# A change to a kernel

A Trainium2 kernel in raw Bass for eight cores. Each change is traced through the code before it is run; then its result is given, and at the end why.

## The inputs

From the reference program:

~~~python
kernel_name = 'mk_seq_preln_d1_jaxref_1024_ed2715'
def setup_inputs(seed: int = 0):
    np.random.seed(seed)
    _w = jnp.asarray
    def _L0_attn_setup():
        import jax, jax.numpy as jnp
        import numpy as np
        B, S, E, H = (2, 2048, 1024, 16)
        D = E // H
        key = jax.random.key(seed)
        ks = jax.random.split(key, 8)
        hidden_states = jax.random.normal(ks[0], (B, S, E), dtype=jnp.float32)
        Wq = jax.random.normal(ks[1], (E, E), dtype=jnp.float32) * 0.02
        Wk = jax.random.normal(ks[2], (E, E), dtype=jnp.float32) * 0.02
        Wv = jax.random.normal(ks[3], (E, E), dtype=jnp.float32) * 0.02
        bq = jnp.zeros((E,), jnp.float32)
        bk = jnp.zeros((E,), jnp.float32)
        bv = jnp.zeros((E,), jnp.float32)
        eye = jnp.eye(E, dtype=jnp.float32)
        Wfq = eye + jax.random.normal(ks[4], (E, E), dtype=jnp.float32) * 0.02
        Wfk = eye + jax.random.normal(ks[5], (E, E), dtype=jnp.float32) * 0.02
        bfq = jnp.zeros((E,), jnp.float32)
        bfk = jnp.zeros((E,), jnp.float32)
        return dict(hidden_states=hidden_states, Wq=Wq, bq=bq, Wk=Wk, bk=bk, Wv=Wv, bv=bv, Wfq=Wfq, bfq=bfq, Wfk=Wfk, bfk=bfk)
    _L0_attn_in = _L0_attn_setup()
    def _L0_ffn_setup():
        import jax, jax.numpy as jnp
        import numpy as np
        HIDDEN = 1024
        INNER = 4096
        def _weight_quant(w):
            scale = 1.0 / jnp.clip(jnp.mean(jnp.abs(w)), 1e-05)
            wq = jnp.clip(jnp.round(w * scale), -1.0, 1.0) / scale
            return w + jax.lax.stop_gradient(wq - w)
        def _act_quant(x):
            scale = 127.0 / jnp.clip(jnp.max(jnp.abs(x), axis=-1, keepdims=True), 1e-05)
            xq = jnp.clip(jnp.round(x * scale), -128.0, 127.0) / scale
            return x + jax.lax.stop_gradient(xq - x)
        def _bitlinear(x, w):
            return jnp.einsum('bsi,oi->bso', _act_quant(x), _weight_quant(w))
        key = jax.random.key(seed)
        k0, k1, k2, k3 = jax.random.split(key, 4)
        x = jax.random.normal(k0, (4, 2048, HIDDEN), dtype=jnp.float32)
        w_gate = jax.random.normal(k1, (INNER, HIDDEN), dtype=jnp.float32) / np.sqrt(HIDDEN)
        w_up = jax.random.normal(k2, (INNER, HIDDEN), dtype=jnp.float32) / np.sqrt(HIDDEN)
        w_down = jax.random.normal(k3, (HIDDEN, INNER), dtype=jnp.float32) / np.sqrt(INNER)
        return {'x': x, 'w_gate': w_gate, 'w_up': w_up, 'w_down': w_down}
    _L0_ffn_in = _L0_ffn_setup()
    _d = {
        "L0_attn_hidden_states": _L0_attn_in["hidden_states"],
        "L0_attn_Wq": _L0_attn_in["Wq"],
        "L0_attn_bq": _L0_attn_in["bq"],
        "L0_attn_Wk": _L0_attn_in["Wk"],
        "L0_attn_bk": _L0_attn_in["bk"],
        "L0_attn_Wv": _L0_attn_in["Wv"],
        "L0_attn_bv": _L0_attn_in["bv"],
        "L0_attn_Wfq": _L0_attn_in["Wfq"],
        "L0_attn_bfq": _L0_attn_in["bfq"],
        "L0_attn_Wfk": _L0_attn_in["Wfk"],
        "L0_attn_bfk": _L0_attn_in["bfk"],
        "L0_ffn_w_gate": _L0_ffn_in["w_gate"],
        "L0_ffn_w_up": _L0_ffn_in["w_up"],
        "L0_ffn_w_down": _L0_ffn_in["w_down"],
    }
    _x0 = _d["L0_attn_hidden_states"]
    _d["L0_attn_hidden_states"] = jax.random.normal(jax.random.fold_in(jax.random.key(seed), 1), (4, 4096, 1024), dtype=_x0.dtype)
    del _x0
    return _d
~~~

## The kernel

This version passes the check below. Parts that the changes do not touch are left out, as marked.

~~~python
import numpy as np
import ml_dtypes
import concourse.bass as bass
import concourse.mybir as mybir
from concourse.bass_utils import run_bass_kernel_spmd
from contextlib import ExitStack
F32 = mybir.dt.float32
F16 = mybir.dt.float16
BF16 = mybir.dt.bfloat16
I32 = mybir.dt.int32
F8 = mybir.dt.float8e4
AX = mybir.AxisListType.X
ALU = mybir.AluOpType
ACTF = mybir.ActivationFunctionType
bfd = ml_dtypes.bfloat16
D = 1024
CH = D // 128
DI = 4096
NPAIR = 8
PSTR = 130
EPS = 1e-5
TQ = 16
TKV = 32
NQ = TQ * 128
ROUND32 = 12582912.0
ROUND16 = 1536.0
DEFER = 5
NE = 8
NWST = 4
NWF = 3
NP1 = 10
NRET = 3
NPRE = 3
LAG = 3
NXF = 6
class Queue:
    def __init__(self, e, sems):
        self.e, self.sems, self.met, self.held, self.n = e, sems, {}, None, 0
    def wait_ge(self, name, value):
        if value <= self.met.get(name, 0):
            return
        self.met[name] = value
        if self.held:
            self.e.wait_ge(*self.held)
        self.held = (self.sems[name], value)
    def put(self, inst, done=None, by=1):
        if self.held:
            inst.wait_op(self.held[0], self.held[1], "sem-ge")
            self.held = None
        if done:
            inst.then_inc(self.sems[done], by)
        return inst
    def tick(self, inst, own):
        self.put(inst, own)
        self.n += 1
        return self.n
    def after(self, own, n):
        self.wait_ge(own, n)
SEMS = """
ids b8 bfk bfq bv dX0 dX1 dX2 dX3 dF4 dF5
dS0 dS1 dS2 dS3 dS4 dS5 dS6 dS7 dW0 dW1 dW2 dW3
dR013 dR014 dR015 dR113 dR114 dR115 dE0 dE1 dE2 dE3 dE4 dL0 dL1
dH0 dH1 dG0 dG1 dY0 dY1 dY2 dY3 dY4 dY5
XT V CK BK K KV Q CQ MN ctx AT G U down
dve memset mv XH XTe VRv CKv castv TK MK TQ MQ rz CQe BKe brep msum mean scale
deq kvsv rden cm x2 mv2 xc r2 mxr f2 sgu aqT h hmx hs hc y
act r r2a VRa CKa casta EK VE VC EQ unit kvsa aq16 silu hq
xb usc hr
""".split()
def build_nc():
    nc = bass.Bass("TRN2", target_bir_lowering=False,
                   dynamic_dma_scratch_size=1024)
    def ext(name, shape, dt=F32):
        return nc.dram_tensor(name, shape, dt, kind="ExternalInput")
    x_own, x_oth = ext("x_own", [NQ, D]), ext("x_oth", [NQ, D])
    w_in = {n: ext(n, [D, D]) for n in ("wk", "wfkT", "wvT", "wq", "wfqT")}
    bk8, bq8 = ext("bk8", [128, CH]), ext("bq8", [128, CH])
    b_in = {n: ext(n, [D]) for n in ("bfk", "bfq", "bv")}
    wg_in, wu_in = ext("wgT", [D, DI]), ext("wuT", [D, DI])
    wd_in = ext("wdT", [DI, D])
    id_b, id_h = ext("id_b", [128, 128], BF16), ext("id_h", [128, 128], F16)
    y_out = nc.dram_tensor("y", [NQ, D], F32, kind="ExternalOutput")
    s_eq = nc.dram_tensor("s_eq", [TQ * D, 128], BF16, kind="Internal")
    s_hq = nc.dram_tensor("s_hq", [2 * DI, 128], BF16, kind="Internal")
    top = [1152]
    def region(size):
        top[0] += size
        assert top[0] <= 229344, top[0]
        return top[0] - size
    def sb(name, n, dt, off):
        return nc.alloc_sbuf_tensor_at(name, [128, n], dt, offset=off)
    rSM = region(4352)
    rWG, rWU, rWC = region(32768), region(32768), region(32768)
    rWV, rXR, rLG = region(16384), region(16384), region(8192)
    rXT, rXH, rVS = region(16384), region(6144), region(4160)
    rBB, rKV, rTM = region(8192), region(2112), region(4096)
    rBV, rEL, rWS = region(4096), region(2048), region(8192 * NWST)
    rHQ = region(4096)
    rJK = rSM + 2304
    identb = sb("identb", 128, BF16, rSM)
    identh = sb("identh", 128, F16, rSM + 256)
    ones = sb("ones", 128, F32, rSM + 512)
    b8 = sb("b8", 2 * CH, F32, rSM + 1024)
    cst = sb("cst", 8, F32, rSM + 1088)
    absc = sb("absc", 48, F32, rSM + 1152)
    msum = sb("msum", 16, F32, rSM + 1344)
    bnst = sb("bnst", 4 * 12, F32, rSM + 1408)
    mv = sb("mv", 4 * 2, F32, rSM + 1600)
    rr = sb("rr", 4, F32, rSM + 1632)
    nm = sb("nm", 8, F32, rSM + 1664)
    zk = sb("zk", 2, F32, rSM + 1696)
    rz = sb("rz", 2, F32, rSM + 1728)
    ks = sb("ks", 8, F32, rSM + 1760)
    rden = sb("rden", 16, F32, rSM + 1792)
    bn2 = sb("bn2", 12, F32, rSM + 1856)
    mv2 = sb("mv2", 2, F32, rSM + 1920)
    l2 = sb("l2", 16, F32, rSM + 1952)
    hmx = sb("hmx", 8, F32, rSM + 2016)
    hsc = sb("hsc", 32, F32, rSM + 2176)
    nw = sb("nw", 2, F32, rSM + 2112)
    lnv = sb("lnv", 4, F32, rSM + 2144)
    wnat = sb("wnat", CH * D, BF16, rWG)
    wfT = sb("wfT", CH * D, BF16, rWG + 16384)
    wg8 = sb("wg8", CH * DI, F8, rWG)
    stage = sb("stage", 8 * D, F32, rWU)
    wu8 = sb("wu8", CH * DI, F8, rWU)
    wcq = sb("wcq", CH * D, BF16, rWC)
    wck = sb("wck", CH * D, BF16, rWC + 16384)
    wd8 = sb("wd8", 32 * D, F8, rWC)
    wv = sb("wv", CH * D, BF16, rWV)
    vra = sb("vra", 4 * D, F32, rWC)
    vrb = [sb(f"vrb{k}", D, F32, o) for k, o in enumerate(
        [rLG + 4096, rBV, rTM, rBB + 4096])]
    hmid = sb("hmid", DI, F32, rWV)
    xr = sb("xr", 4 * D, F32, rXR)
    lg = sb("lg", 2 * D, F32, rLG)
    hqs = sb("hqs", DI, BF16, rLG)
    xTs = [sb(f"xT{k}", D, BF16, o) for k, o in enumerate(
        [rXT, rXT + 2048, rXT + 4096, rXT + 6144, rXT + 8192, rXT + 10240,
         rHQ, rHQ + 2048])]
    eqs = [sb(f"eq{k}", D, BF16, o) for k, o in enumerate(
        [rHQ, rXT + 10240, rXT + 12288, rXT + 14336, rHQ + 2048])]
    NEQ = len(eqs)
    brep = sb("brep", 2 * CH * 128, BF16, rXT + 12288)
    silu = sb("silu", 2 * 512, F32, rXT + 8192)
    hqTa = sb("hqTa", DI, BF16, rXT)
    hqTb = sb("hqTb", DI, BF16, rBB)
    hqTc = sb("hqTc", 2 * D, BF16, rXT + 12288)
    hqTd = sb("hqTd", 2 * D, BF16, rHQ)
    xh = sb("xh", D, BF16, rXH)
    ek = sb("ek", 2 * D, BF16, rXH + 2048)
    aqT = sb("aqT", 2 * D, BF16, rXH)
    aq16 = sb("aq16", D, F16, rXH + 4096)
    vst = sb("vst", 2 * NPAIR * PSTR, BF16, rVS)
    eld = [sb("eld0", D, BF16, rEL), sb("eld1", D, BF16, rVS)]
    bkc = sb("bkc", D, F32, rBB)
    bqc = sb("bqc", D, F32, rBB + 4096)
    kvs = sb("kvs", NPAIR * PSTR, BF16, rKV)
    bvb = sb("bvb", D, F32, rBV)
    tmp = sb("tmp", D, F32, rTM)
    wst = sb("wst", NWST * 2048, F32, rWS)
    keep = [sb("keep0", 4 * 2048, F32, rWG), sb("keep1", 4 * 2048, F32, rWU)]
    junk = sb("junk", 2048, F8, rJK)
    xr2 = sb("xr2", 2 * D, F32, rWS + 8192 * (NWST - 1))
    def hqT_at(t, c):
        if t % 3 < 2:
            b = (hqTa, hqTb)[t % 3]
        else:
            b, c = (hqTc, hqTd)[c // 16], c % 16
        return b, c * 128
    def xf(t, a=0, b=D):
        s = t % NXF
        r = xr if s < 4 else xr2
        s = s % 4
        return r[:, s * D + a:s * D + b]
    def xT_of(i):
        return xTs[i if i < NE else (i - NE) % 5]
    def vraw(i):
        return vra[:, i * D:(i + 1) * D] if i < 4 else vrb[i - 4][...]
    st = ExitStack()
    ps = st.enter_context(nc.psum_tensor("ps", [128, 4096], F32))
    S = {n: st.enter_context(nc.semaphore(n)) for n in SEMS}
    AB = [ps[:, 0:1024], ps[:, 1024:2048]]
    G = [ps[:, 0:512], ps[:, 512:1024]]
    U = [ps[:, 1024:1536], ps[:, 1536:2048]]
    T = ps[:, 2048:2560]
    Tb, Th = T.bitcast(BF16), T.bitcast(F16)
    KB = [ps[:, 2560:3072], ps[:, 3072:3584], ps[:, 3584:4096]]
    def bank4(i):
        return ps[:, 1024 * i:1024 * i + 512].bitcast(BF16)
    wnat3 = wnat[...].rearrange("p (j d) -> p j d", d=D)
    def rows(name, j, dst):
        return (name, j, w_in[name].ap()[j * 128:(j + 1) * 128, :],
                lambda s: s, dst[:, j * D:(j + 1) * D])
    def block(b, h):
        return ("wk", 2 * b + h,
                w_in["wk"].ap()[h * 512:(h + 1) * 512,
                                b * 256:(b + 1) * 256]
                .rearrange("(j p) c -> p j c", p=128),
                lambda s: s.rearrange("p (j c) -> p j c", c=256),
                wnat3[:, 4 * h:4 * h + 4, b * 256:(b + 1) * 256])
    pieces = [rows("wvT", j, wv) for j in range(CH)]
    pieces += [rows("wfkT", j, wfT) for j in range(CH)]
    pieces += [block(b, h) for b in range(4) for h in range(2)]
    for j in range(CH):
        pieces += [rows("wq", j, wnat), rows("wfqT", j, wfT)]
    NC = len(pieces)
    NV = 24
    piece_no = {(c[0], c[1]): n for n, c in enumerate(pieces)}
    EARLY = (NV, NV + 1, NV + 2, NV + 4)
    def slot_of(n):
        return stage[:, (n % 8) * D:(n % 8 + 1) * D]
    def on_dve(n):
        return n >= 8 and (n % 2 == 0 if n < NV else n % 4 != 3)
    cast_at = {}
    for n in range(NC):
        k = "castv" if on_dve(n) else "casta"
        cast_at[n] = (k, 1 + sum(1 for m in range(n) if on_dve(m) == on_dve(n)))
    def cast_of(name, j):
        return cast_at[piece_no[name, j]]
    WI = [wg_in, wu_in, wd_in]
    def unit_src(w, u):
        if w < 2:
            c, h = u // 2, u % 2
            return WI[w].ap()[c * 128:(c + 1) * 128, h * 2048:(h + 1) * 2048]
        return wd_in.ap()[u * 256:(u + 1) * 256, :].rearrange(
            "(c p) i -> p c i", p=128)
    def unit_dst(w, u):
        return (wg8, wu8, wd8)[w][:, u * 2048:(u + 1) * 2048]
    kept = list(range(16 - NRET, 16))
    rest = list(range(16 - NRET))
    units = [(1, 1, u) for u in rest + kept] + [(1, 0, u) for u in rest]
    units += [(2, 1, u) for u in kept] + [(1, 0, u) for u in kept]
    own = [(2, 1, u) for u in rest] + [(2, 0, u) for u in kept + rest]
    for u in range(NP1):
        own[4 * u + 3:4 * u + 3] = [(1, 2, u)]
    units += own
    NA = len(units)
    units += [(1, 2, u) for u in range(NP1, 16)] + [(2, 2, u) for u in range(16)]
    unit_no = {k: n for n, k in enumerate(units)}
    NU = len(units)
    cq_slot = {5 + m: m for m in range(9)}
    slot_q = {i: i - TQ for i in range(TQ, TKV - DEFER)}
    late_q = list(range(TQ - DEFER, TQ))
    slot_len = [4 + (4 if i >= NE else 0) +
                (4 if i in cq_slot or TQ <= i < TKV - DEFER else 0)
                for i in range(TKV - 2)]
    slot_units = {i: [] for i in range(TKV)}
    for n in range(NPRE, NA):
        want = sum(slot_len[:4]) + (n + 1 - NPRE) * sum(slot_len[4:]) / (
            NA - NPRE)
        slot_units[next(i for i in range(TKV - 2) if sum(
            slot_len[:i + 1]) >= want - 1e-6)].append(n)
    slot_of_unit = {n: i for i, l in slot_units.items() for n in l}
    mean_at = {slot_of_unit[unit_no[1, w, 15]] + 2: w for w in range(2)}
    ffn_units = {}
    n1 = NA
    for t, at_oc in enumerate([(1, 2, 3, 4, 5, 6), (2, 3, 4, 6, 7),
                               (2, 3, 4, 5, 6, 7), (2, 3, 4, 5, 6)]):
        ffn_units[t] = {oc: n1 + k for k, oc in enumerate(at_oc)}
        n1 += len(at_oc)
    assert n1 == NU
    wslot_of, k = [], 0
    for n, (p_, w, u) in enumerate(units):
        if w < 2 and u in kept:
            wslot_of.append(None)
        else:
            if n == NA:
                k = 0
            wslot_of.append(k % (NWST if n < NA else NWF))
            k += 1
    prev_in_slot, loaded = {}, {}
    for n, s in enumerate(wslot_of):
        if s is None:
# ... lines 275 to 284 left out
    def wslot(n):
        s = wslot_of[n]
        if s is None:
            k = units[n][2] - 16 + NRET
            return keep[units[n][1]][:, k * 2048:(k + 1) * 2048]
        return wst[:, s * 2048:(s + 1) * 2048]
    def start_unit(q, n):
        p_, w, u = units[n]
        dst = wslot(n)
        if w == 2:
            dst = dst.rearrange("p (c i) -> p c i", i=D)
        if wslot_of[n] is None:
            if w == 0:
                q.wait_ge("CQ", 9)
            else:
                q.wait_ge(*cast_at[NC - 1])
                q.wait_ge(*cast_at[NC - 2])
        elif prev_in_slot[n] is not None:
            q.wait_ge("unit", prev_in_slot[n] + 1)
        q.put(q.e.dma_start(dst, unit_src(w, u)), loaded[n][0], 16)
# ... lines 305 to 320 left out
    bank_of["Q", late_q[3]], bank_of["Q", late_q[4]] = 0, 1
    def raw_done(i):
        return ("VRv", 1) if i == 2 else ("VRa", i + 1 if i < 2 else i)
    def cke_done(m):
        return ("CKv" if m % 2 == 0 else "CKa", m // 2 + 1)
    def x_done(i):
        return f"dX{i % 4}", 16 * (i // 4 + 1)
    def x2in_done(t):
        s = t % NXF
        return ((f"dX{s}", 16 * (8 + t // NXF + 1)) if s < 4 else
                (f"dF{s}", 16 * (t // NXF + 1)))
    def y_done(t):
        return f"dY{t % NXF}", 16 * (t // NXF + 1)
    def eqs_done(t):
        return f"dE{t % NEQ}", 16 * (t // NEQ + 1)
    def eld_done(t):
        return f"dL{t % 2}", 16 * (t // 2 + 1)
    def ctx_bank(t, part):
        return KB[part] if t <= LAG + 1 else (KB[0], T, KB[0])[part]
    lg1 = lg[:, D:2 * D]
    lq_at = {t: lg1 for t in range(TQ - DEFER + 1)}
    lq_at[late_q[1]] = lg[:, 0:D]
    lq_at[late_q[2]] = hmid[:, 2 * D:3 * D]
    lq_at[late_q[3]] = lg1
    lq_at[late_q[4]] = hmid[:, 3 * D:4 * D]
    def xsrc(i):
        t, src = (i, x_oth) if i < TQ else (i - TQ, x_own)
        return src.ap()[t * 128:(t + 1) * 128, :]
    def tensor(e):
        pe = Queue(e, S)
        free = [raw_done(0), raw_done(1)]
        t_free = [raw_done(2)]
        def product(key, lhs, rhs, freed):
            b = bank_of[key]
            pe.wait_ge(*free[b])
            free[b] = freed
            for h in range(2):
                for c in range(CH):
                    pe.put(e.matmul(AB[b][:, 512 * h:512 * h + 512], lhs(c),
                                    rhs[:, c * D + 512 * h:c * D + 512 * h + 512],
                                    start=(c == 0), stop=(c == CH - 1)),
                           key[0] if h == 1 and c == CH - 1 else None)
        def x_lhs(i):
            x = xT_of(i)
            return lambda c: x[:, c * 128:c * 128 + 128]
        def col_lhs(m):
            return lambda c: wnat[:, c * D + m * 128:c * D + m * 128 + 128]
        def brep_lhs(k):
            return lambda c: brep[:, k * D + c * 128:k * D + c * 128 + 128]
        def transposes(i, out):
            pe.wait_ge("XH", i + 1)
            pe.wait_ge("ids", 32)
            for c in range(CH):
                pe.put(e.transpose(out[:, c * 128:(c + 1) * 128],
                                   xh[:, c * 128:(c + 1) * 128], identb[...]),
                       "XT" if c == CH - 1 else None)
        def v4(i, j):
            pe.wait_ge("XTe", i + 1)
            pe.wait_ge(*cast_of("wvT", j))
            for h in range(2):
                pe.put(e.matmul(
                    ps[:, 1024 * i + 512 * h:1024 * i + 512 * h + 512],
                    xT_of(i)[:, j * 128:j * 128 + 128],
                    wv[:, j * D + 512 * h:j * D + 512 * h + 512],
                    start=(j == 0), stop=(j == CH - 1)),
                    "V" if h == 1 and j == CH - 1 else None)
        def xt(i):
            pe.wait_ge(*t_free[0])
            transposes(i, Tb)
            t_free[0] = ("XTe", i + 1)
        def kv(i):
            s = i % 2
            pe.wait_ge("VRv", 1)
            pe.wait_ge(*raw_done(3))
            pe.wait_ge("VC", i + 1)
            for pr in range(NPAIR):
                pe.put(e.matmul(
                    KB[pr // 3][:, PSTR * (pr % 3):PSTR * (pr % 3) + 129],
                    ek[:, s * D + pr * 128:s * D + pr * 128 + 128],
                    vst[:, s * 1040 + pr * PSTR:s * 1040 + pr * PSTR + 129],
                    start=(i == 0 and pr % 3 == 0),
                    stop=(i == TKV - 1 and pr in (2, 5, 7))),
                    "KV" if pr == NPAIR - 1 else None)
        def k_(i):
            pe.wait_ge("XTe", i + 1)
            pe.wait_ge(*cke_done(7))
            pe.wait_ge(*cke_done(6))
            product(("K", i), x_lhs(i), wck, ("TK", i + 1))
        def v_(i):
            pe.wait_ge("XTe", i + 1)
            product(("V", i), x_lhs(i), wv,
                    raw_done(i) if i < NE else ("VC", i + 1))
        def q_(t):
            pe.wait_ge("CQe", 8)
            product(("Q", t), x_lhs(TQ + t), wcq, ("TQ", t + 1))
        def mean(w):
            pe.wait_ge("msum", order_of_scale[w])
            pe.wait_ge(*t_free[0])
            pe.put(e.matmul(T[:, 0:1], ones[...], msum[:, w:w + 1], start=True,
                            stop=True), "MN")
            t_free[0] = ("mean", order_of_scale[w])
        x_in = [9.9, 12.9, 16.3, 21.1]
        w_in_at = [9.8, 11.4, 14.6, 16.2, 19.4, 21.0, 22.6, 24.2]
        order4 = [(x_in[i] - 1.4, i, -1) for i in range(4)]
        order4 += [(max(x_in[i], w_in_at[j]), i, j) for i in range(4)
                   for j in range(CH)]
        for _, i, j in sorted(order4):
            if j < 0:
                transposes(i, bank4(i))
            else:
                v4(i, j)
        xt(4)
        for i in range(4, NE):
            if i + 1 < NE:
                xt(i + 1)
            v_(i)
        for m in range(CH):
            for j in (7, 6):
                pe.wait_ge(*cast_of("wfkT", j))
            for j in (2 * (m // 2), 2 * (m // 2) + 1):
                pe.wait_ge(*cast_of("wk", j))
            product(("CK", m), col_lhs(m), wfT, cke_done(m))
        pe.wait_ge("brep", 1)
        pe.wait_ge(*free[bank_of["BK"]])
        for h in range(2):
            for c in range(CH):
                pe.put(e.matmul(AB[bank_of["BK"]][:, 512 * h:512 * h + 512],
                                brep_lhs(0)(c),
                                wfT[:, c * D + 512 * h:c * D + 512 * h + 512],
                                start=(c == 0), stop=(c == CH - 1)),
                       "BK" if h == 1 and c == CH - 1 else None)
        free[bank_of["BK"]] = ("BKe", 1)
        k_(0)
        k_(1)
        for i in range(TKV):
            if i == NE:
                kv(i - 1)
            if i >= NE:
                v_(i)
            if i in slot_q:
                q_(slot_q[i])
            if i in cq_slot:
                m = cq_slot[i]
                if m < 8:
                    pe.wait_ge(*cast_of("wq", 7))
                    pe.wait_ge(*cast_of("wfqT", 7))
                else:
                    pe.wait_ge("brep", 2)
                product(("CQ", m), col_lhs(m) if m < 8 else brep_lhs(1), wfT,
                        ("CQe", m + 1))
            if i in mean_at:
                mean(mean_at[i])
            if i == TKV - 1:
                q_(late_q[0])
            elif i:
                k_(i + 1)
            if i >= NE:
                kv(i)
            elif i:
                kv(i - 1)
            if NE <= i + 2 < TKV:
                xt(i + 2)
        q_(late_q[1])
        def ctx(t, part, bank):
            prs = range(3 * part, min(3 * part + 3, NPAIR))
            pe.wait_ge("kvsv", 1)
            pe.wait_ge("kvsa", 1)
            pe.wait_ge(*eld_done(t))
            for k, pr in enumerate(prs):
                pe.put(e.matmul(
                    bank[:, PSTR * k:PSTR * k + PSTR],
                    eld[t % 2][:, pr * 128:pr * 128 + 128],
                    kvs[:, pr * PSTR:pr * PSTR + PSTR],
                    start=(k == 0), stop=(pr in (2, 5, 7))),
                    "ctx" if pr in (2, 5, 7) else None)
        def aq_transposes(t):
            pe.wait_ge(*t_free[0])
            pe.wait_ge("aq16", t + 1)
            for c in range(CH):
                pe.put(e.transpose(Th[:, c * 128:(c + 1) * 128],
                                   aq16[:, c * 128:(c + 1) * 128], identh[...]),
                       "AT" if c == CH - 1 else None)
            t_free[0] = ("aqT", t + 1)
        def down(t, h):
            if t:
                pe.wait_ge("y", 2 * (t - 1) + h + 1)
            else:
                pe.wait_ge("cm", 3 * (LAG + 1) + 2 + h)
            for c in range(32):
                b, o = hqT_at(t, c)
                pe.wait_ge(f"dG{c // 16}", 16 * (t + 1))
                pe.wait_ge("unit", unit_no[2, 2, c // 2] + 1)
                pe.put(e.matmul(
                    KB[1 + h], b[:, o:o + 128],
                    wd8[:, c * D + 512 * h:c * D + 512 * h + 512],
                    start=(c == 0), stop=(c == 31)),
                    "down" if c == 31 else None)
        def half(t, oc, out, w8, done):
            a = aqT[:, (t % 2) * D:(t % 2 + 1) * D]
            for c in range(CH):
                pe.put(e.matmul(
                    out, a[:, c * 128:c * 128 + 128],
                    w8[:, c * DI + 512 * oc:c * DI + 512 * oc + 512],
                    start=(c == 0), stop=(c == CH - 1)),
                    done if c == CH - 1 else None)
        for p in range(3):
            ctx(0, p, KB[p])
        q_(late_q[2])
        q_(late_q[3])
        q_(late_q[4])
        aq_transposes(0)
        for t in range(TQ):
            if 0 < t <= LAG:
                pe.wait_ge("cm", 3 * t + 3)
                for k in range(3):
                    ctx(t + 1, k, KB[k])
            for oc in range(8):
                b = oc % 2
                k = 8 * t + oc
                if k < 2:
                    pe.wait_ge("TQ", late_q[3] + 1)
                else:
                    pe.wait_ge("silu", k - 1)
                pe.wait_ge("aqT", t + 1)
                pe.wait_ge("unit", last_w + 1)
                half(t, oc, G[b], wg8, "G")
                if k < 2:
                    pe.wait_ge("TQ", late_q[4] + 1)
                else:
                    pe.wait_ge("h", k - 1)
                half(t, oc, U[b], wu8, "U")
                if t == 1 and oc == 1:
                    mean(2)
                if oc == 0 and (t == 0 or LAG < t < TQ - 1):
                    pe.wait_ge("cm", 3 * t + 3)
                    ctx(t + 1, 0, KB[0])
                    if t == 0:
                        ctx(t + 1, 1, KB[1])
                        ctx(t + 1, 2, KB[2])
                    else:
                        pe.wait_ge(*t_free[0])
                        ctx(t + 1, 1, T)
                        t_free[0] = ("cm", 3 * (t + 1) + 2)
                if LAG < t < TQ - 1 and oc == 1:
                    pe.wait_ge("cm", 3 * (t + 1) + 1)
                    ctx(t + 1, 2, KB[0])
                if t + 1 < TQ and oc == 6:
                    aq_transposes(t + 1)
            if t >= LAG:
                down(t - LAG, 0)
                down(t - LAG, 1)
        for t in range(TQ - LAG, TQ):
            down(t, 0)
            down(t, 1)
    def sync(e):
        sp = Queue(e, S)
        def load(sem, out, in_):
            sp.put(e.dma_start(out, in_), sem, 16)
        def load_x(i):
            if i >= 4:
                sp.wait_ge("XH", i - 3)
            load(x_done(i)[0], xr[:, (i % 4) * D:(i % 4 + 1) * D], xsrc(i))
        def load_bias(n, dst):
            load(n, dst[...], b_in[n].ap().rearrange("(a d) -> a d", a=1)
                 .broadcast_to([128, D]))
        def load_piece(n):
            if n >= 8:
                sp.wait_ge(*cast_at[n - 8])
            load(f"dS{n % 8}", pieces[n][3](slot_of(n)), pieces[n][2])
        load("ids", identb[...], id_b.ap())
        load("ids", identh[...], id_h.ap())
        load_x(0)
        load_x(1)
        load_piece(0)
        load_piece(1)
        load_x(2)
        load_piece(2)
        load_piece(3)
        load_x(3)
        for n in range(4, 8):
            load_piece(n)
        for i in range(4, NE):
            load_x(i)
        load("b8", b8[:, 0:CH], bk8.ap())
        load("b8", b8[:, CH:2 * CH], bq8.ap())
        for n in range(8, NV):
            load_piece(n)
        load_bias("bfk", bkc)
        for n in range(4):
            start_unit(sp, n)
        for n in range(NV, NV + 8):
            load_piece(n)
        start_unit(sp, 4)
        def load_xf(t):
            if t < 4:
                sp.wait_ge("XH", TKV - 3 + t)
            elif t < NXF:
                sp.wait_ge("unit", last_x + 1)
            else:
                sp.wait_ge(*y_done(t - NXF))
            load(x2in_done(t)[0], xf(t), xsrc(TQ + t))
        for i in range(TKV):
            if i < 2:
                for n in range(NV + 8 + 4 * i, NV + 12 + 4 * i):
                    load_piece(n)
            if i == NE:
                sp.wait_ge("VE", 8)
                load_bias("bfq", bqc)
                load_bias("bv", bvb)
            if 4 <= i < TKV - 4:
                load_x(i + 4)
            elif i >= TKV - 4:
                load_xf(i + 4 - TKV)
            for n in slot_units[i]:
                if n > 4 and wslot_of[n] is not None:
                    start_unit(sp, n)
        def load_eld(t):
            if t >= 2:
                sp.wait_ge("ctx", 3 * (t - 2) + 3)
            elif t == 1:
                sp.wait_ge("KV", TKV)
            sp.wait_ge(*eqs_done(t))
            sp.put(e.dma_start(eld[t % 2][...],
                               s_eq.ap()[t * D:(t + 1) * D, :], transpose=True),
                   eld_done(t)[0], 16)
        def store_y(t):
            sp.wait_ge("y", 2 * t + 2)
            sp.put(e.dma_start(y_out.ap()[t * 128:(t + 1) * 128, :], xf(t)),
                   y_done(t)[0], 16)
        def hq_rows(t, h):
            o = (t % 2) * DI + 2048 * h
            return s_hq.ap()[o:o + 2048, :]
        def hq_out(t):
            for h in range(2):
                if t >= 2:
                    sp.wait_ge(f"dG{h}", 16 * (t - 1))
                sp.wait_ge("hq", 4 * t + 2 * h + 2)
                sp.put(e.dma_start(
                    hq_rows(t, h).rearrange("(c n) k -> n c k", n=128),
                    hqs[:, 2048 * h:2048 * h + 2048].rearrange(
                        "p (c k) -> p c k", k=128)), f"dH{h}", 16)
        def hq_back(t):
            for h in range(2):
                if t >= 3:
                    sp.wait_ge("down", 2 * (t - 3) + 2)
                sp.wait_ge("Q", TQ)
                sp.wait_ge("EQ", TQ - 1)
                for k in range(NEQ):
                    sp.wait_ge(*eqs_done(TQ - 1 - k))
                sp.wait_ge(f"dH{h}", 16 * (t + 1))
                b, o = hqT_at(t, 16 * h)
                sp.put(e.dma_start(b[:, o:o + 2048], hq_rows(t, h),
                                   transpose=True), f"dG{h}", 16)
        load_eld(0)
        for n in range(NA, NA + NWF):
            start_unit(sp, n)
        load_eld(1)
        load_xf(4)
        load_xf(5)
        for t in range(TQ):
            if t + 2 < TQ:
                load_eld(t + 2)
            if t:
                hq_out(t - 1)
                hq_back(t - 1)
            if t > LAG:
                store_y(t - 1 - LAG)
            if NXF <= t + 2 < TQ:
                load_xf(t + 2)
        hq_out(TQ - 1)
        hq_back(TQ - 1)
        for t in range(TQ - 1 - LAG, TQ):
            store_y(t)
        for t in range(TQ - NXF, TQ):
            sp.wait_ge(*y_done(t))
        sp.put(e.nop())
    def vector(e):
        v = Queue(e, S)
        def cast(n):
            name, j, _, view, out = pieces[n]
            v.wait_ge(f"dS{n % 8}", 16 * (n // 8 + 1))
            if n >= NV:
                v.wait_ge("BK", 1)
            v.put(e.tensor_copy(out, view(slot_of(n))), "castv")
        def stats(i):
            s = i % 4
            v.wait_ge(*x_done(i))
            for h in range(2):
                k = v.tick(e.bn_stats(
                    bnst[:, s * 12 + 6 * h:s * 12 + 6 * h + 6],
                    xr[:, s * D + 512 * h:s * D + 512 * h + 512]), "dve")
            v.after("dve", k)
            v.put(e.bn_aggr(mv[:, 2 * s:2 * s + 2],
                            bnst[:, s * 12:s * 12 + 12]), "mv")
        def x_hat(i):
            s = i % 4
            v.wait_ge("r", i + 1)
            if i:
                v.wait_ge("XT", i)
            v.put(e.tensor_scalar(
                xh[...], xr[:, s * D:(s + 1) * D], mv[:, 2 * s:2 * s + 1],
                rr[:, s:s + 1], op0=ALU.subtract, op1=ALU.mult), "XH")
        def xt_out(i):
            v.wait_ge("XT", i + 1)
            v.put(e.tensor_copy(xT_of(i)[...], bank4(i) if i < 4 else Tb), "XTe")
        def tk(i):
            v.wait_ge("K", i + 1)
            v.wait_ge("BKe", 1)
            if i:
                v.wait_ge("EK", i)
            v.put(e.tensor_tensor(lg[:, 0:D], AB[bank_of["K", i]], bkc[...],
                                  op=ALU.add), "TK")
            v.wait_ge("TK", i + 1)
            v.put(e.reduce_max(nm[:, i % 2:i % 2 + 1], lg[:, 0:D], axis=AX,
                               negate=True), "MK")
        def tq(t):
            v.wait_ge("Q", t + 1)
            v.wait_ge("CQe", 9)
            if 0 < t <= TQ - DEFER:
                v.wait_ge("EQ", t)
            elif t == late_q[1]:
                v.wait_ge("EK", TKV)
            elif t == late_q[3]:
                v.wait_ge("EQ", late_q[0] + 1)
            v.put(e.tensor_tensor(lq_at[t], AB[bank_of["Q", t]], bqc[...],
                                  op=ALU.add), "TQ")
        def mq(t):
            v.wait_ge("TQ", t + 1)
            if t >= 6:
                v.wait_ge("EQ", t - 5)
            v.put(e.reduce_max(nm[:, 2 + t % 6:3 + t % 6], lq_at[t], axis=AX,
                               negate=True), "MQ")
        def cke(m):
            v.wait_ge("CK", m + 1)
            v.put(e.tensor_copy(wck[:, m * D:(m + 1) * D],
                                AB[bank_of["CK", m]]), "CKv")
        def cqe(m):
            b = AB[bank_of["CQ", m]]
            v.wait_ge("CQ", m + 1)
            if m < 8:
                v.wait_ge("VE", m // 2 + 1)
                v.put(e.tensor_copy(wcq[:, m * D:(m + 1) * D], b), "CQe")
            else:
                v.wait_ge("bfq", 16)
                v.put(e.tensor_tensor(bqc[...], bqc[...], b, op=ALU.add), "CQe")
        def mean1(w):
            v.wait_ge("unit", unit_no[1, w, 15] + 1)
            v.put(e.reduce_sum(msum[:, w:w + 1], absc[:, 16 * w:16 * w + 16],
                               axis=AX), "msum")
        def mean2(w):
            v.wait_ge("MN", order_of_scale[w])
            v.put(e.tensor_scalar(
                msum[:, 12 + w:13 + w], T[:, 0:1], 1.0 / (D * DI), EPS,
                op0=ALU.mult, op1=ALU.max), "mean")
            v.wait_ge("mean", order_of_scale[w])
            v.put(e.reciprocal(msum[:, 4 + w:5 + w], msum[:, 12 + w:13 + w]),
                  "scale")
            v.put(e.tensor_scalar(
                msum[:, 8 + w:9 + w], msum[:, 12 + w:13 + w],
                1.0 / 127.0 if w < 2 else 1.0, None, op0=ALU.mult), "deq")
        v.put(e.memset(ones[...], 1.0), "memset")
        v.put(e.memset(cst[:, 0:1], EPS), "memset")
        v.put(e.memset(cst[:, 1:2], -ROUND32), "memset")
        v.put(e.memset(kvs[...], 0.0), "memset")
        stats(0)
        stats(1)
        x_hat(0)
        xt_out(0)
        x_hat(1)
        stats(2)
        xt_out(1)
        x_hat(2)
        xt_out(2)
        stats(3)
        x_hat(3)
        xt_out(3)
        stats(4)
        stats(5)
        x_hat(4)
        v.wait_ge("V", 3)
        v.put(e.tensor_copy(vraw(2), ps[:, 2048:3072]), "VRv")
        xt_out(4)
        x_hat(5)
        for i in range(5, NE):
            if i + 1 < NE:
                stats(i + 1)
            xt_out(i)
            if i + 1 < NE:
                x_hat(i + 1)
            cast(2 * i - 2)
        v.wait_ge("b8", 32)
        for k in range(2):
            v.put(e.tensor_copy(
                brep[:, k * D:(k + 1) * D].rearrange("p (c m) -> p c m", m=128),
                b8[:, k * CH:(k + 1) * CH].rearrange("p (c m) -> p c m", m=1)
                .broadcast_to([128, CH, 128])), "brep")
        for n in (14, 16, 18):
            cast(n)
        cke(0)
        cast(20)
        cke(2)
        cast(22)
        cke(4)
        cke(6)
        v.wait_ge("bfk", 16)
        v.wait_ge("BK", 1)
        v.put(e.tensor_tensor(bkc[...], bkc[...], AB[bank_of["BK"]],
                              op=ALU.add), "BKe")
        cast(NV)
        cast(NV + 1)
        tk(0)
        cast(NV + 2)
        tk(1)
        cast(NV + 4)
        for i in range(TKV):
            v.wait_ge("EK", i + 1)
            v.put(e.reciprocal(rz[:, i % 2:i % 2 + 1], zk[:, i % 2:i % 2 + 1]),
                  "rz")
            if NE <= i + 2 < TKV:
                x_hat(i + 2)
            if i < 4:
                for n in range(NV + 4 * i, NV + 4 * i + 4):
                    if n not in EARLY and on_dve(n):
                        cast(n)
            if NE <= i + 3 < TKV:
                stats(i + 3)
            if i in mean_at:
                mean1(mean_at[i])
                mean2(mean_at[i])
            if i in slot_q:
                tq(slot_q[i])
                mq(slot_q[i])
            if i in cq_slot:
                cqe(cq_slot[i])
            if 0 < i < TKV - 1:
                tk(i + 1)
            if NE <= i + 2 < TKV:
                xt_out(i + 2)
        tq(late_q[0])
        v.wait_ge("KV", TKV)
        pv = KB[0][:, 0:3 * PSTR].rearrange("p (c k) -> p c k", k=PSTR)
        kv = kvs[:, 0:3 * PSTR].rearrange("p (c k) -> p c k", k=PSTR)
        for h in range(2):
            p0 = 64 * h
            v.put(e.tensor_copy(kv[p0:p0 + 64, :, p0:p0 + 64],
                                pv[p0:p0 + 64, :, p0:p0 + 64]))
            v.put(e.tensor_copy(kv[p0:p0 + 64, :, 128 + h:129 + h],
                                pv[p0:p0 + 64, :, 128:129]),
                  "kvsv" if h else None)
        mq(late_q[0])
        tq(late_q[1])
        def ctx(t, part, bank):
            npr = 3 if part < 2 else 2
            r = rden[:, 6 * part:6 * part + 2 * npr]
            pv = bank[:, 0:npr * PSTR].rearrange("p (c k) -> p c k", k=PSTR)
            o = tmp[:, 384 * part:384 * part + npr * 128]
            x2 = xf(t, 384 * part, 384 * part + npr * 128)
            n = 3 * t + part + 1
            v.wait_ge("ctx", n)
            v.put(e.reciprocal(r.rearrange("p (c k) -> p c k", k=2),
# ... lines 881 to 928 left out
        def ln2c(t):
            s = 8 * (t % 2)
            v.wait_ge("xc", t + 1)
            k = v.tick(e.tensor_reduce(l2[:, s + 1:s + 2], tmp[...], axis=AX,
                                       op=ALU.max, apply_absolute_value=True),
                       "dve")
            v.after("dve", k)
# ... lines 936 to 954 left out
        def aqt(t):
            s = t % 2
            v.wait_ge("AT", t + 1)
            v.put(e.tensor_scalar(aqT[:, s * D:(s + 1) * D], Th, -ROUND16, None,
                                  op0=ALU.add), "aqT")
# ... lines 960 to 985 left out
        def h_(t, oc):
# ... lines 987 to 999 left out
            if oc % 2:
                v.wait_ge("h", n)
                v.put(e.tensor_reduce(
                    hmx[:, s2 + k:s2 + k + 1], hmid[:, D * k:D * k + D],
                    axis=AX, op=ALU.max, apply_absolute_value=True), "hmx")
        def h_scale(t):
            s, s2 = 8 * (t % 4), 4 * (t % 2)
            v.wait_ge("hmx", 4 * t + 4)
            k = v.tick(e.tensor_reduce(hsc[:, s:s + 1], hmx[:, s2:s2 + 4],
                                       axis=AX, op=ALU.max), "dve")
            v.after("dve", k)
            v.put(e.tensor_scalar(hsc[:, s + 1:s + 2], hsc[:, s:s + 1], EPS,
                                  1.0 / 127.0, op0=ALU.max, op1=ALU.mult), "hc")
            v.wait_ge("hc", t + 1)
            v.put(e.reciprocal(hsc[:, s + 2:s + 3], hsc[:, s + 1:s + 2]), "hs")
# ... lines 1015 to 1048 left out
        def rstd(i):
            s = i % 4
            a.wait_ge("memset", 4)
            a.wait_ge("mv", i + 1)
            k = a.tick(e.activation(lnv[:, s:s + 1], mv[:, 2 * s + 1:2 * s + 2],
                                    ACTF.Ln, bias=cst[:, 0:1], scale=1.0), "act")
            a.after("act", k)
            a.put(e.activation(rr[:, s:s + 1], lnv[:, s:s + 1], ACTF.Exp,
                               bias=0.0, scale=-0.5), "r")
        def cast(n):
            name, j, _, view, out = pieces[n]
            a.wait_ge(f"dS{n % 8}", 16 * (n // 8 + 1))
            if n >= NV:
                a.wait_ge("BK", 1)
            a.put(e.activation(out, view(slot_of(n)), ACTF.Copy, bias=0.0,
                               scale=1.0), "casta")
        def v_raw(i):
            b = (ps[:, 1024 * i:1024 * i + 1024] if i < 4 else
                 AB[bank_of["V", i]])
            a.wait_ge("V", i + 1)
            a.put(e.activation(vraw(i), b, ACTF.Copy, bias=0.0, scale=1.0),
                  "VRa")
        def cke(m):
            a.wait_ge("CK", m + 1)
            a.put(e.activation(wck[:, m * D:(m + 1) * D], AB[bank_of["CK", m]],
                               ACTF.Copy, bias=0.0, scale=1.0), "CKa")
# ... lines 1075 to 1132 left out
        def ek_(i):
            a.wait_ge("MK", i + 1)
            if i >= 2:
                a.wait_ge("KV", i - 1)
            a.put(e.activation(
                ek[:, (i % 2) * D:(i % 2 + 1) * D], lg[:, 0:D], ACTF.Exp,
                bias=nm[:, i % 2:i % 2 + 1], scale=1.0,
                accum_out=zk[:, i % 2:i % 2 + 1]), "EK")
# ... lines 1141 to 1221 left out
        def aq(t):
            s = 8 * (t % 2)
            a.wait_ge("f2", t + 1)
            if t:
                a.wait_ge("AT", t)
            a.put(e.activation(aq16[...], tmp[...], ACTF.Copy, bias=ROUND16,
                               scale=l2[:, s + 4:s + 5]), "aq16")
# ... lines 1229 to 1244 left out
        def hq_(t, g):
            if t:
                a.wait_ge(f"dH{g // 2}", 16 * t)
            else:
                a.wait_ge("EQ", TQ - 1)
            a.wait_ge("hr", 4 * t + g + 1)
            a.put(e.activation(
                hqs[:, g * D:(g + 1) * D], hmid[:, g * D:(g + 1) * D],
                ACTF.Copy, bias=-ROUND32, scale=1.0), "hq")
# ... lines 1254 to 1273 left out
        def unit(n):
            p_, w, u = units[n]
            if p_ == 1:
                return
            b = wslot(n)
            if wslot_of[n] is None:
                g.wait_ge("unit", unit_no[1, w, u] + 1)
            else:
                g.wait_ge(*loaded[n])
            g.wait_ge("scale", order_of_scale[w])
            g.put(e.tensor_scalar(b, b, msum[:, 4 + w:5 + w], ROUND32,
                                  op0=ALU.mult, op1=ALU.add), "usc")
        def x_bias(t):
            g.wait_ge("bv", 16)
            g.wait_ge(*x2in_done(t))
            g.put(e.tensor_tensor(xf(t), xf(t), bvb[...], op=ALU.add), "xb")
        def h_round(t, k):
            o = hmid[:, k * D:(k + 1) * D]
            s = 8 * (t % 4) + 2
            g.wait_ge("hs", t + 1)
            g.put(e.tensor_scalar(o, o, hsc[:, s:s + 1], ROUND32, op0=ALU.mult,
                                  op1=ALU.add), "hr")
# ... lines 1296 to 1318 left out
def _layouts(inputs):
    def f32(n):
        return np.asarray(inputs[n], np.float32)
    hs = f32("L0_attn_hidden_states")
    B, S, _ = hs.shape
# ... lines 1324 to 1349 left out
def kernel(**inputs):
    nc = build_nc()
    res = run_bass_kernel_spmd(nc, _layouts(inputs), core_ids=list(range(8)))
    B, S, E = inputs["L0_attn_hidden_states"].shape
    out = np.empty((B, S, E), np.float32)
    half = S // 2
    for c in range(2 * B):
        b, h = c // 2, c % 2
        out[b, h * half:(h + 1) * half] = res.results[c]["y"]
    return out
~~~

## The check

Each version is built for the chip and then run in the instruction-level simulator with its race detector on. The run must end, and the outputs must be finite and agree with the reference within bounds. A version can fail by a data race, a semaphore race, a deadlock, NaN or inf, wrong values, a read of memory that it has not written, or a refusal by the build. The simulator fills memory that was never written with NaN and refuses most reads of bytes that still belong to an earlier tile.

## Change 1, to the kernel above

~~~diff
--- before.py
+++ after.py
@@ -81,7 +81,7 @@
     id_b, id_h = ext("id_b", [128, 128], BF16), ext("id_h", [128, 128], F16)
     y_out = nc.dram_tensor("y", [NQ, D], F32, kind="ExternalOutput")
     s_eq = nc.dram_tensor("s_eq", [TQ * D, 128], BF16, kind="Internal")
-    s_hq = nc.dram_tensor("s_hq", [2 * DI, 128], BF16, kind="Internal")
+    s_hq = nc.dram_tensor("s_hq", [TQ * DI, 128], BF16, kind="Internal")
     top = [1152]
     def region(size):
         top[0] += size
@@ -648,12 +648,10 @@
             sp.put(e.dma_start(y_out.ap()[t * 128:(t + 1) * 128, :], xf(t)),
                    y_done(t)[0], 16)
         def hq_rows(t, h):
-            o = (t % 2) * DI + 2048 * h
+            o = t * DI + 2048 * h
             return s_hq.ap()[o:o + 2048, :]
         def hq_out(t):
             for h in range(2):
-                if t >= 2:
-                    sp.wait_ge(f"dG{h}", 16 * (t - 1))
                 sp.wait_ge("hq", 4 * t + 2 * h + 2)
                 sp.put(e.dma_start(
                     hq_rows(t, h).rearrange("(c n) k -> n c k", n=128),
@@ -682,11 +680,17 @@
                 load_eld(t + 2)
             if t:
                 hq_out(t - 1)
-                hq_back(t - 1)
+            if t == 3:
+                hq_back(0)
+            if t == 4:
+                hq_back(1)
+            if t >= 4:
+                hq_back(t - 2)
             if t > LAG:
                 store_y(t - 1 - LAG)
             if NXF <= t + 2 < TQ:
                 load_xf(t + 2)
+        hq_back(TQ - 2)
         hq_out(TQ - 1)
         hq_back(TQ - 1)
         for t in range(TQ - 1 - LAG, TQ):
~~~

### Trace

1. The diff, in order.
 - `s_hq` grows from `2 * DI` rows to `TQ * DI` rows in DRAM.
 - `hq_rows` takes its offset from `t * DI` instead of `(t % 2) * DI`.
 - `hq_out` loses the wait on `dG0`/`dG1` at `16 * (t - 1)`.
 - In the sync loop, `hq_back(t - 1)` becomes `hq_back(0)` at t=3, `hq_back(1)` and `hq_back(2)` at t=4, then `hq_back(t - 2)`.
 - After the loop, `hq_back(TQ - 2)` is added ahead of `hq_out(15)` and `hq_back(15)`.

2. Shape and bounds. `TQ * DI` is 16 * 4096 = 65536 rows of 128 BF16, which is 16 MiB of DRAM. The last slice is t=15, h=1: o = 61440 + 2048 = 63488, ending at 65536. That is in bounds. No SBUF region moves.

3. Coverage of the returns, run by hand. t=1 issues out(0). t=2 issues out(1). t=3 issues out(2), back(0). t=4 issues out(3), back(1), back(2). t=5 issues out(4), back(3). t=9 issues out(8), back(7). t=15 issues out(14), back(13). The tail issues back(14), out(15), back(15). Each return is issued exactly once and in ascending order, so after back(t) the total on `dG{h}` is 16*(t+1), the value that `down` waits for.

4. Does the removed wait leave a DRAM hazard? It protected the rows of tile t-2 from being overwritten by `hq_out(t)` before their return. With `o = t * DI + 2048 * h`, tiles occupy disjoint rows and each row is written once. Read after write stays ordered by `sp.wait_ge(f"dH{h}", 16 * (t + 1))` in `hq_back`. Is that count exact? `hq_` waits for `dH{g // 2}` at `16 * t` before writing the hqs half, and `hq_out(t)` waits for `hq` at 4t+2h+2, so out(t) on one semaphore starts only after out(t-1) landed. The DRAM side closes, and so does reuse of `hqs`.

5. Destination buffers. `hqT_at` rotates by t % 3: hqTa, hqTb, and hqTc with hqTd. back(3) rewrites hqTa after `down` reaches 2, meaning both halves of `down(0)`. back(4) waits for 4, back(14) for 24, back(15) for 26. These waits are inside `hq_back`, which is untouched. back(0) to back(2) hit three different buffers and need no down wait.
 The earlier owners (`xT`, `brep`, `eqs`, `bkc`, `bqc`, `vrb[3]`) are covered by the retained waits on `Q`, `EQ` and `eqs_done`; later issue does not weaken them.

6. Deadlock at the first consumer. PE calls `down(0)` at the end of its t=3 and waits for `dG0` at 16. Sync issues back(0) only after load_eld(5) and out(2).
 load_eld(5) needs `ctx` at 3*3+3 = 12, which is ctx(3), issued at PE t=2. out(2) needs `hq` up to 12, which comes from hmid of tile 2, fed by G/U of PE t=2. Could tile 2's `hq` depend on `down(0)`? hmx for tile 2 follows h of tile 2, and the chain hmx, hs, hr, hq contains no `down` in the printed lines. PE reaches `down(0)` only after U(3,7), which waits for h at 30, so the vector queue is already inside tile 3. Parts of h_, gpsimd and the activation order are left out; the printed lines give no cycle.

7. Next trips. PE t=4 calls `down(1)`, waiting for 32. Sync t=4 has load_eld(6) (ctx 15, ctx(4), issued at PE t=3), out(3) (hq 16, from PE t=3 halves), then back(1) and back(2), with no down wait. `down(1)` is therefore supplied. PE t=5 calls `down(2)`, already issued by sync t=4.
 Sync t=5: load_eld(7) needs ctx(5) from PE t=4, out(4) needs hq of tile 4, and back(3) needs `down(0)`. PE t=6 then uses back(3).

8. Middle and end. At sync t=9, out(8) rests on PE t=8 and back(7) on `down(4)`, which PE issued at t=7; its consumer `down(7)` is at PE t=10. store_y(5) rests on `down(5)` at PE t=8.
 In the tail, back(14) needs `down(11)`, at PE t=14. out(15) needs halves of PE t=15, which need nothing from back(14). back(15) needs `down(12)`, fed by back(12) of sync t=14. `down(13)` to `down(15)` then run in the PE tail. No cycle appears.

9. Does the moved return block stores or loads? At t=4, store_y(0) and load_xf(6) follow back(1) and back(2), whose dH waits are already implied by out(1) and out(2) completing before hq_ of tiles 2 and 3 could run. The remaining down waits point to older tiles than before, so the sync queue stalls less.

10. Semaphore suspicion: back(1) and back(2) are now issued back to back, both adding 16 to `dG0`. Can `down(1)`, waiting for 32, be met by increments of back(2)? The Trainium skill's DMA page warns that two DMAs in flight on one semaphore can fill a count early, and that completion is not FIFO per issuing engine. On silicon that is a real exposure.
 The `down` wait in back(t) proves back(t-3) landed, so up to three returns may now be outstanding, where the removed wait held it to about two.

11. Is this class new? In the version before, back(0) and back(1) have no completion wait between them: out(1) skipped the dG wait because t < 2, and back(1) waits for Q, EQ, dE and dH only. Yet `down(0)` waited for dG at 16, and out(2) did too, with both possibly in flight. That version passed with its detector on. So the checker evidently accepts ascending increments from one queue on that semaphore. This is evidence about the checker, not a guarantee of the chip, and a detector sensitive to depth or overlap leaves a residual risk.

12. Transposes in flight together: load_eld and hq_back all issue from SP, one stream. The skill's corruption warning concerns different streams. The printed lines show no transpose elsewhere, though the gpsimd and activation parts are partly left out.

13. Weighing. Bounds, data ordering, buffer rotation and progress all close. The riskiest new access is back(2) issued right behind back(1) on shared `dG`. Its buffers are separated by `hqT_at` with t % 3 and the retained `down` wait; its count is the only open exposure and already exists in the passing version. The forecast is a pass, with a semaphore race as the leading alternative.

Verdict before the run: it passes the check (chance of passing: 79 in 100).

### Result

The version failed with a semaphore race.

~~~text
SemaphoreRace: SP (I-8218) increments semaphore 138:dG0 from 16 to 32 and is not ordered after PE (I-2857)'s wait for it >= 16, which can be met by SP (I-8213) (incremented it to 16) and also by this update: on hardware the wait may pass after either.
~~~

## Trying a fix

PE's wait for dG0 >= 16 is in `down(0)`; `back(0)` meets it, and `back(1)` raises dG0 to 32. Before the change, `hq_out(1)` was queued between these returns, and `back(1)` waited for its dH0 count of 32. By the Trainium skill's DMA page, that strongly ordered increment lands after earlier writes of its engine, so it put `back(0)` first. Moving `hq_back(0)` to t == 3 places it behind `hq_out(2)`, so the dH0 wait no longer covers it; step 11 missed this. `back(1)` to `back(2)`, `back(12)` to `back(13)` and `back(13)` to `back(14)` lose that order too, on both halves. Each return must wait for its predecessor's count. `hq_back` is the place: it covers every pair and half, and restores no wait before `hq_out`.

~~~diff
--- before.py
+++ after.py
@@ -660,4 +660,6 @@
         def hq_back(t):
             for h in range(2):
+                if t:
+                    sp.wait_ge(f"dG{h}", 16 * t)
                 if t >= 3:
                     sp.wait_ge("down", 2 * (t - 3) + 2)
~~~

Before `back(t)` the SP queue waits for `16 * t` on the same half, so the increment to `16 * (t + 1)` follows all increments that `down(t - 1)` counts. The previous return is already issued and needs nothing from later SP work, so the wait adds no cycle. The dH counts stay ordered through `hq_`. The remaining risk is a fault the first message hid in left-out vector or Pool order; it weighs little. Chance of passing: 88 in 100.

The patched version passed the check.

The run confirms that the one wait in `hq_back` leaves no fault for the check to report; the patched version was not run on a chip. It cures the fault: each return's increments follow all of the previous return's on the same `dG{h}`. It gives up the overlap of consecutive returns of one half, in the four pairs that had lost their order: 0 and 1, 1 and 2, 12 and 13, 13 and 14. "Each return must wait for its predecessor's count" was stricter than needed, because the other pairs were already ordered. The enlarged `s_hq` and the later returns stay.

## Why change 1 failed

The message's rule decides the case. An increment that a wait did not count is safe when it is ordered after the wait, or after the increments that the wait counted; `hq_back(1)` had neither. Its `down` wait is skipped by `if t >= 3`. Before the change, the place of `hq_out(1)` in the queue gave the second order.

A chip can be harmed: the Trainium skill's DMA page says a second DMA's early engine completions can fill a shared count, so `down(0)` could read `hqTa` before it has fully landed.

The trace in hindsight. Step 10 raised the right fault on a neighbouring pair, `down(1)` against `hq_back(2)`. Step 11 then closed it wrongly: "both possibly in flight" was asserted of the earlier version, and "no completion wait between them" overlooked what the `dH0` wait in `hq_back(1)` proved about a DMA queued behind `hq_back(0)`.

Comparing issue positions would have shown the difference. Before, return T was issued at sync trip T+1, ahead of `hq_out(T+1)`, whose `dH` count return T+1 waits for. After the change, return T comes behind `hq_out(T+1)` for T from 2 to 13, behind `hq_out(2)` for T=0 and behind `hq_out(3)` for T=1; only return 14 still goes ahead of `hq_out(15)`. Position against `hq_out` is not the whole account: in trips 4 to 13 `load_xf(t + 2)` waits for the `dY` count of the store queued just behind return t-2. That strongly ordered count lands after the return's writes, so returns 2 to 11 were each still ordered before the next one. Step 11's "the checker evidently accepts ascending increments from one queue" is therefore unfounded, and so is step 13's claim that the exposure "already exists in the passing version". Step 13 is also wrong that data ordering closes, since the reads in `down(0)` rest on that same `dG0` count.

The recounts in steps 3, 7 and 8 hold. Step 10's bound of three outstanding returns also holds, but its "about two" for the version before counts the removed wait alone and leaves out the `dH` wait in `hq_back`. The patched version makes the missing order explicit in `hq_back`, so it no longer depends on where `hq_out` stands in the queue.

To carry over. When a DMA that shares a counting semaphore is issued later, check for each wait whether its own DMA is still proved finished before the next increment on that semaphore, or whether that increment is ordered after the wait. A pass of the earlier issue order proves neither.
